# A change to a kernel

A Trainium2 kernel in raw Bass. Each change is traced through the code before it is run; then its result is given, and at the end why.

## The inputs

From the reference program:

~~~python
kernel_name = 'mk_xattn_ffn_d1_seqx_r8_db92a5'
~~~

The reference program's inputs, by name, type and shape:

~~~text
x: float32 [8, 128, 512]
ctx_4096: float32 [8, 128, 512]
L0_xattn_Wq: float32 [512, 4096]
L0_xattn_Wk: float32 [512, 512]
L0_xattn_Wv: float32 [512, 512]
L0_xattn_Wo: float32 [4096, 512]
L0_ffn_weight: float32 [512, 512]
L0_ffn_bias: float32 [512]
L0_ffn_gate_w: float32 [8, 512]
L0_ffn_in_channel_scale: float32 [8, 512]
L0_ffn_out_channel_scale: float32 [8, 512]
~~~

## The kernel

This version passes the check below. Parts that the changes do not touch are left out, as marked.

~~~python
import concourse.bass as bass
from concourse import mybir
from contextlib import ExitStack
HI, LO = 0, 1
TERMS = ((HI, HI), (HI, LO), (LO, HI))
def xattn_ffn(nc, x, ctx, wq, wk, wv, wo, ffn_w, ffn_b, gate_w, in_cs, out_cs, out):
    fp32 = mybir.dt.float32
    f32r = mybir.dt.float32r
    ALU = mybir.AluOpType
    ACT = mybir.ActivationFunctionType
    AX = mybir.AxisListType
    P = 128
    B, T, D = x.shape
    HC = D // P
    HEADS = wq.shape[1] // P
    G = wk.shape[1] // P
    QH = 4
    QUADS = HEADS // G // QH
    KEYS = 2 * T
    KC = KEYS // P
    E = gate_w.shape[0]
    HALF = 4
    NHALF = B // HALF
    UNITS = NHALF * QH
    PRE_UNITS = 2 * B + 2 * G * NHALF
    SCALE = float(P) ** -0.5
    EPS = 1e-5
    OS = 4
    LEAD = 3
    NB = KEYS // 32
    QB = P // 32
    es = ExitStack()
    with es:
        def sb(stack, name, shape, dt=fp32):
            return stack.enter_context(nc.sbuf_tensor(name, shape, dt))
        def sem(name):
            return es.enter_context(nc.semaphore(name))
        k_park = nc.dram_tensor("k_park", (G, P, B, 2, KEYS), fp32).ap()
        v_park = nc.dram_tensor("v_park", (G, P, B, 2, KC, P), fp32).ap()
        p_park = nc.dram_tensor("p_park", (4, QB, P, KC * QH * 32), fp32).ap()
        r_park = nc.dram_tensor("r_park", (4, QB, QH, 32), fp32).ap()
        xT = sb(es, "xT", [P, 2, HC, B * T], f32r)
# ... lines 43 to 64 left out
        with ExitStack() as pre:
            wv_pair = sb(pre, "wv_pair", [P, 2, HC, D], f32r)
            craw = sb(pre, "craw", [P, B, D])
            cT = sb(pre, "cT", [P, 2, HC, B * T], f32r)
            wk_pair = sb(pre, "wk_pair", [P, 2, HC, D], f32r)
            v_stage = sb(pre, "v_stage", [P, 2, G, 2, KC, P], f32r)
            k_stage = sb(pre, "k_stage", [P, 2, HALF, 2, QB, KC, 32], f32r)
        with ExitStack() as att:
            kg = sb(att, "kg", [P, B, 2, KEYS], f32r)
            vg = sb(att, "vg", [P, B, 2, KC, P], f32r)
            qT = sb(att, "qT", [P, 2, QH, B * T], f32r)
            wo_pair = sb(att, "wo_pair", [P, 2, QH, D], f32r)
            prob = sb(att, "prob", [P, 2, 2, KEYS])
            p_turned = sb(att, "p_turned", [P, 2, NB, QH, 32])
            p_high = sb(att, "p_high", [P, QB, KC, QH * 32], f32r)
            r_all = sb(att, "r_all", [P, 2, P * QH])
            p_low = sb(att, "p_low", [P, 2, QB, KC, QH * 32], f32r)
            oT = sb(att, "oT", [P, 2, QH, T], f32r)
            gbias = sb(att, "gbias", [P, 1])
# ... lines 84 to 91 left out
        sgnT = wq_pair[:, HI]
        z_pair = wq_pair[:, LO].rearrange("p (n s) (c t) -> p n s c t", n=2, c=HC)
        bank = [es.enter_context(nc.psum_tensor(f"bank{i}", [P, 512], fp32)) for i in range(8)]
        s_bank, t_bank, proj_bank = bank[0:2], bank[2:4], bank[6:8]
        av_bank, wo_bank = bank[4], bank[5]
        router_bank = t_bank * (B // 2)
        gmin = [bank_[:, 2 * P:2 * P + 1] for bank_ in router_bank]
        gexp = [bank_[:, 3 * P:3 * P + E] for bank_ in router_bank]
        oscale_bank = [proj_bank[0]] * B
        prod_bank = [proj_bank[1]] * (B - 3) + [wo_bank, s_bank[0]]
        last_prod = [s_bank[1], av_bank]
        x_in = [sem(f"x_in{b}") for b in range(B)]
        c_in = [sem(f"c_in{b}") for b in range(B)]
        wv_in = [sem(f"wv_in{c}") for c in range(HC)]
# ... lines 106 to 114 left out
        scales_hi, scales_ready, route3_zeroed = (
            sem("scales_hi"), sem("scales_ready"), sem("route3_zeroed"))
        wv_hi, wv_lo, wk_hi, wk_lo, wq_hi, wq_lo, wo_hi, wo_lo = (
            sem(n) for n in ("wv_hi", "wv_lo", "wk_hi", "wk_lo", "wq_hi", "wq_lo", "wo_hi", "wo_lo"))
        stats_ready, mv_ready, rstd_ready, rstd_step, y_ready = (
            sem(n) for n in ("stats_ready", "mv_ready", "rstd_ready", "rstd_step", "y_ready"))
        xt_ready, xt_hi, xt_lo, ct_ready, ct_hi, ct_lo = (
            sem(n) for n in ("xt_ready", "xt_hi", "xt_lo", "ct_ready", "ct_hi", "ct_lo"))
        proj_ready, proj_hi, proj_lo = sem("proj_ready"), sem("proj_hi"), sem("proj_lo")
        first_hi, first_lo = sem("first_hi"), sem("first_lo")
        s_ready, max_ready, exp_ready, turned, p_parked, p_in, r_parked, r_in = (
            [sem(f"{n}{p}") for p in range(2)]
            for n in ("s_ready", "max_ready", "exp_ready", "turned", "p_parked", "p_in", "r_parked",
                      "r_in"))
        rsum_ready, r_ready, o_scaled = sem("rsum_ready"), sem("r_ready"), sem("o_scaled")
        p_hi, p_lo, av_ready, o_hi, o_lo, wo_ready, wo_free, acc_ready = (
            sem(n) for n in ("p_hi", "p_lo", "av_ready", "o_hi", "o_lo", "wo_ready", "wo_free",
                             "acc_ready"))
        sgn_step, sgn_ready, sgnt_ready, sgnt_copied, gatet_ready, gatet_copied = (
            sem(n) for n in ("sgn_step", "sgn_ready", "sgnt_ready", "sgnt_copied", "gatet_ready",
                             "gatet_copied"))
        yt_ready, yt_copied, logit_ready, gmin_ready, gbias_ready, gexp_ready, route_ready = (
            sem(n) for n in ("yt_ready", "yt_copied", "logit_ready", "gmin_ready", "gbias_ready",
                             "gexp_ready", "route_ready"))
        gsum_ready, grec_ready, gfac_ready = (sem(n) for n in ("gsum_ready", "grec_ready", "gfac_ready"))
        routet_ready, routet_copied, iscale_ready, oscale_ready, oscale_copied = (
            sem(n) for n in ("routet_ready", "routet_copied", "iscale_ready", "oscale_ready",
                             "oscale_copied"))
        route_hi = sem("route_hi")
        z_ready, z_hi, z_lo, ffn_ready, scaled_ready, bias_added, out_ready = (
            sem(n) for n in ("z_ready", "z_hi", "z_lo", "ffn_ready", "scaled_ready", "bias_added",
                             "out_ready"))
        half_ready, half_scaled, half_out = sem("half_ready"), sem("half_scaled"), sem("half_out")
        block = es.enter_context(nc.Block())
        def count(g, per_quad, qd, k):
            return g * (QUADS * per_quad) + (per_quad * qd + k)
        def quad_after(g, qd, k):
            return (g, qd + k) if qd + k < QUADS else (g + 1, qd + k - QUADS)
        def step_after(g, qd, t, k):
            return (g, qd, t + k) if t + k < B else (*quad_after(g, qd, 1), t + k - B)
        def pairs(g, qd, t):
            return g * (QUADS * B // 2) + (B // 2 * qd + t // 2 + 1)
        def head_cols(h):
            return slice(h * P, (h + 1) * P)
        def steps(g, qd, k):
            return g * (QUADS * B) + (B * qd + k + 1)
        def open_loop(engine, *semaphores):
            for s in semaphores:
                engine.sem_inc(s, 1)
        @block.sync
        def _(sp):
            wq_v = wq.rearrange("(c p) n -> p c n", p=P)
            wo_v = wo.rearrange("(h p) n -> p h n", p=P)
            def words(pair):
                return pair.bitcast(fp32)
            def load_x(b):
                sp.dma_start(acc[:, b, :], x[b]).then_inc(x_in[b], 16)
            def load_c(b):
                sp.dma_start(craw[:, b, :], ctx[b]).then_inc(c_in[b], 16)
            def load_wq(g, quad, c):
                cols = bass.ds(g * (QUADS * QH * P) + quad * QH * P, QH * P)
                sp.dma_start(raw_a[:, c, :], wq_v[:, c, cols]).then_inc(wq_in, 16)
            def load_wo(g, quad, h):
                head = bass.ds(g * (QUADS * QH) + quad * QH + h, 1)
                sp.dma_start(raw_b[:, h, :], wo_v[:, head, :].rearrange("p a n -> p (a n)")
                             ).then_inc(wo_in, 16)
            def load_k(g, b):
                sp.dma_start(words(kg[:, b, :, :]), k_park[g, :, b, :, :]).then_inc(k_in[b], 16)
            def load_v(g, b):
                sp.dma_start(words(vg[:, b, :, :, :]), v_park[g, :, b, :, :, :]).then_inc(v_in[b], 16)
            load_c(0)
            for c in range(HC):
                if c == 2:
                    load_x(0)
                sp.dma_start(raw_a[:, c, :], wv[c * P:(c + 1) * P, :]).then_inc(wv_in[c], 16)
            for b in range(1, B):
                load_c(b)
                load_x(b)
                if b == 4:
                    sp.dma_start(raw_b[:, :, :], wk.rearrange("(c p) n -> p c n", p=P)
                                 ).then_inc(wk_in, 16)
            sp.dma_start(gate_raw[0:E, :], gate_w).then_inc(gate_in, 16)
            sp.dma_start(bias_b[:, :], ffn_b.rearrange("(a n) -> a n", a=1).broadcast_to((P, D))
                         ).then_inc(bias_in, 16)
            for b in range(B):
                sp.wait_ge(proj_lo, 2 * b + 2)
                sp.dma_start(v_park[:, :, b].rearrange("g p s c k -> p g (s c k)"),
                             words(v_stage[:, b % 2]).rearrange("p g s c k -> p g (s c k)")
                             ).then_inc(v_parked[b % 2], 16)
                if b == 3:
                    sp.wait_ge(wv_lo, HC)
                    for c in range(HC):
                        load_wq(0, 0, c)
            sp.wait_ge(wk_lo, HC)
            for h in range(QH):
                load_wo(0, 0, h)
            sp.wait_ge(xt_ready, B)
            for part, src in enumerate((in_cs, out_cs)):
                for r in range(3):
                    sp.dma_start(y[32 * r:32 * r + E, part, :], src).then_inc(scales_in, 16)
            for u in range(G * NHALF):
                g, half = divmod(u, NHALF)
                sp.wait_ge(proj_lo, 2 * B + 2 * u + 2)
                sp.dma_start(k_park[g, :, half * HALF:(half + 1) * HALF].rearrange(
                    "p b s k -> p (b s k)"), words(k_stage[:, u % 2]).rearrange("p b s j c k -> p (b s j c k)")
                    ).then_inc(k_parked[u % 2], 16)
                if u == 2:
                    sp.wait_ge(proj_ready, 2 * B)
                    sp.wait_ge(ct_ready, B)
                    for i in range(2):
# ... lines 225 to 236 left out
            for i in range(2):
                sp.wait_ge(v_parked[i], 16 * (B // 2))
                sp.wait_ge(k_parked[i], 16 * (G * NHALF // 2))
            sp.wait_ge(proj_ready, PRE_UNITS)
            def park_p(g, qd, t):
                for p in range(2):
                    sp.wait_ge(turned[p], steps(g, qd, t + 1))
                sp.dma_start(p_park[t % 4].rearrange("i (r j) e -> (i r) (j e)", j=QB),
                             p_turned[:, t % 2].rearrange("p k h q -> p (k h q)")
                             ).then_inc(p_parked[t % 2], 16)
                sp.wait_ge(r_ready, steps(g, qd, t + 1))
                for i in range(QB):
                    sp.dma_start(r_park[t % 4, i], r_turned[32 * i:32 * i + QH, t % 2]
                                 ).then_inc(r_parked[t % 2], 16)
            def fetch_p(g, qd, t, first=False):
                sp.wait_ge(p_parked[t % 2], 16 * pairs(g, qd, t))
                if not first:
                    sp.wait_ge(av_ready, steps(g, qd, t - 1))
                sp.dma_start(words(p_low[:, t % 2]).rearrange("p i c q -> p i (c q)"),
                             p_park[t % 4].rearrange("i p e -> p i e")).then_inc(p_in[t % 2], 16)
            def fetch_r(g, qd, t, first=False):
                sp.wait_ge(r_parked[t % 2], 16 * QB * pairs(g, qd, t))
                if not first:
                    sp.wait_ge(o_scaled, steps(g, qd, t - 2))
                sp.dma_start(r_all[:, t % 2],
                             r_park[t % 4].rearrange("(a i) h q -> a (i h q)", a=1).broadcast_to((P, P * QH))
                             ).then_inc(r_in[t % 2], 16)
# ... lines 264 to 268 left out
            def step(g, qd, t, last):
# ... lines 270 to 277 left out
                if not final:
                    for h in {1: (0, 1), 5: (2,), 6: (3,)}.get(t, ()):
                        sp.wait_ge(wo_lo, count(g, QH, qd, QH))
                        load_wo(*quad_after(g, qd, 1), h)
                    ng, nqd = quad_after(g, qd, 1)
                    for c in {2: (0, 1), 3: (2,), 4: (3,)}.get(t, ()):
                        sp.wait_ge(wq_lo, count(ng, QH, nqd, QH))
                        if last:
                            sp.dma_start(raw_a[:, c, :], ffn_w[c * P:(c + 1) * P, :]).then_inc(ffn_in[c], 16)
                        else:
                            load_wq(*quad_after(g, qd, 2), c)
                if qd == QUADS - 1 and not last:
# ... lines 290 to 294 left out
            def group(g, last):
                for qd in range(QUADS):
                    for t in range(B):
                        step(g, qd, t, last)
# ... lines 299 to 309 left out
        def _(pool):
# ... lines 311 to 316 left out
            pool.affine_select(out=ident[:, :], in_=ident[:, :], compare_op=ALU.not_equal, fill=1.0,
                               base=0, pattern=[[-1, P]], channel_multiplier=1
                               ).then_inc(const_ready, 1)
            def split_lo(pair, raw, c, hi_sem, hi_count, lo_sem):
                pool.wait_ge(hi_sem, hi_count)
                nc.gpsimd.tensor_tensor(pair[:, LO, c, :], raw[:, c, :], pair[:, HI, c, :],
                                        ALU.subtract).then_inc(lo_sem, 1)
            def make_rstd(i):
                sign = 1.0 if i < B else -1.0
# ... lines 326 to 348 left out
            def bias_add(b):
                pool.wait_ge(y_ready, B + b + 1)
                nc.gpsimd.tensor_tensor(acc[:, b], acc[:, b], bias_b[:, :], ALU.add
                                        ).then_inc(bias_added, 1)
            def ffn_add(b):
                pool.wait_ge(scaled_ready, b + 1)
                pool.wait_ge(bias_added, b + 1)
                nc.gpsimd.tensor_tensor(acc[:, b], acc[:, b], oscale[:, b % OS], ALU.add
                                        ).then_inc(out_ready, 1)
            def p_rest(g, qd, t):
                pool.wait_ge(p_hi, steps(g, qd, t + 1))
                part = p_low[:, t % 2].rearrange("p i c q -> p (i c q)")
                nc.gpsimd.tensor_tensor(part, part.bitcast(fp32),
                                        p_high[:, :].rearrange("p i c q -> p (i c q)"),
                                        ALU.subtract).then_inc(p_lo, 1)
            def wq_rest(g, qd, h):
                cols = head_cols(h)
                pool.wait_ge(wq_hi, count(g, QH, qd, h + 1))
                nc.gpsimd.tensor_tensor(wq_pair[:, LO, :, cols], raw_a[:, :, cols],
                                        wq_pair[:, HI, :, cols], ALU.subtract).then_inc(wq_lo, 1)
            def wo_rest(g, qd, h):
                pool.wait_ge(wo_hi, count(g, QH, qd, h + 1))
                nc.gpsimd.tensor_tensor(wo_pair[:, LO, h, :], raw_b[:, h, :], wo_pair[:, HI, h, :],
                                        ALU.subtract).then_inc(wo_lo, 1)
            def sgn(c):
                pool.wait_ge(ffn_in[c], 16)
                if c == 0:
                    pool.wait_ge(scales_ready, 1)
                else:
                    pool.wait_ge(sgn_ready, c)
                nc.gpsimd.tensor_scalar(y[:, 0], raw_a[:, c], 0.0, None, ALU.is_lt
                                        ).then_inc(sgn_step, 1)
                pool.wait_ge(sgn_step, 2 * c + 1)
                nc.gpsimd.tensor_scalar(raw_a[:, c], raw_a[:, c], 0.0, None, ALU.is_gt
                                        ).then_inc(sgn_step, 1)
                pool.wait_ge(sgn_step, 2 * c + 2)
                nc.gpsimd.tensor_tensor(raw_a[:, c], raw_a[:, c], y[:, 0], ALU.subtract
                                        ).then_inc(sgn_ready, 1)
            def step(g, qd, t, last):
                if t == 0:
                    for h in range(QH):
                        wo_rest(g, qd, h)
                p_rest(*step_after(g, qd, t, 1))
                if t >= B - 3 and not last:
                    wq_rest(*quad_after(g, qd, 2), t - (B - 3))
                if t == 1 and not (last and qd == QUADS - 1):
                    wq_rest(*quad_after(g, qd, 1), 3)
                if last and qd == QUADS - 2 and 3 <= t < 3 + HC:
                    sgn(t - 3)
            def final_step(t):
                g, qd = G - 1, QUADS - 1
                if t + 1 < B:
                    p_rest(g, qd, t + 1)
                make_rstd(B + t - 1)
                if t >= 2:
                    bias_add(t - 2)
                if t >= 4:
                    ffn_add(t - 4)
            def group(g, last):
                for qd in range(QUADS):
                    for t in range(B):
                        if last and qd == QUADS - 1 and t > 0:
                            final_step(t)
                        else:
                            step(g, qd, t, last)
            wq_rest(0, 1, 0)
# ... lines 415 to 426 left out
            pool.wait_ge(route_ready, B)
            bias_add(B - 1)
            ffn_add(B - 3)
            ffn_add(B - 2)
        @block.scalar
        def _(act):
            open_loop(act, *exp_ready, p_hi, o_hi)
            def copy(dst, src):
                return nc.scalar.activation(dst, src, ACT.Copy)
            def split_hi(pair, raw, c, sem_):
                copy(pair[:, HI, c, :], raw[:, c, :]).then_inc(sem_, 1)
            def xt_half(b):
                act.wait_ge(xt_ready, b + 1)
                copy(xT[:, HI, :, b * T:(b + 1) * T],
                     t_bank[0][:, :].rearrange("p (c t) -> p c t", c=HC)).then_inc(xt_hi, 1)
            def ct_half(b):
                act.wait_ge(ct_ready, b + 1)
                copy(cT[:, HI, :, b * T:(b + 1) * T],
                     t_bank[1][:, :].rearrange("p (c t) -> p c t", c=HC)).then_inc(ct_hi, 1)
            for c in range(HC):
                act.wait_ge(wv_in[c], 16)
                split_hi(wv_pair, raw_a, c, wv_hi)
                if c == 0:
                    ct_half(0)
            xt_half(0)
            for b in range(B):
                if b >= 2:
                    act.wait_ge(v_parked[b % 2], 16 * (b // 2))
                for kc in range(KC):
                    n = 2 * b + kc
                    if b + 1 < B:
                        (ct_half, xt_half)[kc](b + 1)
                    act.wait_ge(proj_ready, n + 1)
                    copy(v_stage[:, b % 2, :, HI, kc, :],
                         proj_bank[n % 2][:, :].rearrange("p (g d) -> p g d", g=G)
                         ).then_inc(proj_hi, 1)
                if b == 5:
                    act.wait_ge(wk_in, 16)
                    for c in range(HC):
                        split_hi(wk_pair, raw_b, c, wk_hi)
            act.wait_ge(gatet_ready, 1)
            copy(gateT[:, :, :], t_bank[0][:, 0:HC * E].rearrange("p (c e) -> p c e", c=HC)
                 ).then_inc(gatet_copied, 1)
            act.wait_ge(wq_in, 16 * HC)
            for c in range(HC):
                split_hi(wq_pair, raw_a, c, wq_hi)
            for u in range(G * NHALF):
                if 3 <= u < 6:
                    if u == 3:
                        act.wait_ge(scales_in, 96)
                        act.wait_ge(zeroed, 2)
                    rows = slice(32 * (u - 3), 32 * (u - 3) + E)
                    copy(scales[rows], y[rows]).then_inc(scales_hi, 1)
                if u >= 2:
                    act.wait_ge(k_parked[u % 2], 16 * (u // 2))
                for kc in range(KC):
                    n = 2 * B + 2 * u + kc
                    act.wait_ge(proj_ready, n + 1)
                    copy(k_stage[:, u % 2, :, HI, :, kc, :],
                         proj_bank[n % 2][:, :].rearrange("p (b r j) -> p b j r", b=HALF, j=QB)
                         ).then_inc(proj_hi, 1)
            for i in range(2):
                act.wait_ge(v_parked[i], 16 * (B // 2))
            def q_half(g, qd, u, first=False):
                half, h = divmod(u, QH)
                act.wait_ge(proj_ready, count(g, UNITS, qd, PRE_UNITS + u + 1))
                if not first:
                    act.wait_ge(s_ready[h // 2], steps(g, qd, HALF * (half + 1) - B))
                done = 0
                if first and u == QH - 1:
                    done = T
                    nc.scalar.activation(qT[:, HI, h, 0:T], proj_bank[u % 2][:, 0:T], ACT.Copy,
                                         scale=SCALE).then_inc(first_hi, 1)
                    act.wait_ge(first_lo, 1)
                nc.scalar.activation(qT[:, HI, h, half * 512 + done:(half + 1) * 512],
                                     proj_bank[u % 2][:, done:512], ACT.Copy, scale=SCALE
                                     ).then_inc(proj_hi, 1)
            def exps(g, qd, t, p, first=False):
                act.wait_ge(max_ready[p], steps(g, qd, t + 1))
                act.wait_ge(turned[p], steps(g, qd, t))
                if not first:
                    act.wait_ge(rsum_ready, steps(g, qd, t - 1))
                for j in range(2):
                    h = 2 * p + j
                    ins = nc.scalar.activation(prob[:, p, j], s_bank[p][:, j * KEYS:(j + 1) * KEYS],
                                               ACT.Exp, bias=nmax[:, p, j:j + 1],
                                               accum_out=esum[:, t % 2, h:h + 1])
                ins.then_inc(exp_ready[p], 1)
            def p_half(g, qd, t, first=False):
                act.wait_ge(p_in[t % 2], 16 * pairs(g, qd, t))
                if not first:
                    act.wait_ge(av_ready, steps(g, qd, t))
                    act.wait_ge(p_lo, steps(g, qd, t))
                copy(p_high[:, :].rearrange("p i c q -> p (i c q)"),
                     p_low[:, t % 2].bitcast(fp32).rearrange("p i c q -> p (i c q)")).then_inc(p_hi, 1)
            def wq_half(g, qd, h):
                cols = head_cols(h)
                if h == 0:
                    act.wait_ge(wq_in, 16 * count(g, HC, qd, HC))
                act.wait_ge(proj_ready, count(g, UNITS, qd, PRE_UNITS + QH + h + 1 - UNITS))
                copy(wq_pair[:, HI, :, cols], raw_a[:, :, cols]).then_inc(wq_hi, 1)
            def wo_half(g, qd, h):
                if h == 0:
                    act.wait_ge(wo_in, 16 * count(g, QH, qd, QH))
                if h < QH - 1:
                    act.wait_ge(wo_free, count(g, QH - 1, qd, h + 1))
                else:
                    act.wait_ge(wo_ready, steps(g, qd, 0))
                split_hi(wo_pair, raw_b, h, wo_hi)
            def o_half(g, qd, t):
                act.wait_ge(o_scaled, steps(g, qd, t))
                act.wait_ge(wo_ready, steps(g, qd, t))
                copy(oT[:, HI].rearrange("p h (i q) -> p h i q", i=QB),
                     av_bank[:, :].rearrange("p (i h q) -> p h i q", i=QB, h=QH)).then_inc(o_hi, 1)
            def sgn_copy(c):
                act.wait_ge(sgnt_ready, c + 1)
                copy(sgnT[:, c, :], proj_bank[c % 2][:, :]).then_inc(sgnt_copied, 1)
            def routet_copy(b):
                act.wait_ge(routet_ready, b + 1)
                act.wait_ge(oscale_ready, b)
                copy(routeT[:, :], router_bank[b][:, 0:T]).then_inc(routet_copied, 1)
            def oscale_copy(b):
                act.wait_ge(oscale_ready, b + 1)
                if b >= OS:
                    act.wait_ge(out_ready, b - OS + 1)
                act.wait_ge(gfac_ready, b + 1)
                nc.scalar.activation(oscale[:, b % OS], oscale_bank[b][:, :], ACT.Copy,
                                     scale=gfac[:, b:b + 1]).then_inc(oscale_copied, 1)
            def z_half(b):
                act.wait_ge(z_ready, b + 1)
                if b >= 2:
                    act.wait_ge(ffn_ready, b - 1)
                copy(z_pair[:, b % 2, HI], router_bank[b][:, :].rearrange("p (c t) -> p c t", c=HC)
                     ).then_inc(z_hi, 1)
            def yt_copy(b):
                act.wait_ge(yt_ready, b + 1)
                if b >= 2:
                    act.wait_ge(z_ready, b - 1)
                    act.wait_ge(logit_ready, b - 1)
                copy(yT[:, b % 2], router_bank[b][:, :].rearrange("p (c t) -> p c t", c=HC)
                     ).then_inc(yt_copied, 1)
            def gate_exp(b):
                act.wait_ge(gbias_ready, b + 1)
                nc.scalar.activation(gexp[b], router_bank[b][:, 0:E], ACT.Exp, bias=gbias[:, :],
                                     scale=rstd[:, B + b:B + b + 1]).then_inc(gexp_ready, 1)
# ... lines 572 to 592 left out
            def ffn_norm(b):
                i = B + b
                if b == 0:
                    act.wait_ge(sgn_ready, HC)
                elif b >= 2:
                    act.wait_ge(yt_ready, b - 1)
                act.wait_ge(mv_ready, i + 1)
                nc.scalar.activation(y[:, i % 2], acc[:, b, :], ACT.Identity, bias=mv[:, i, 0:1],
                                     scale=-1.0).then_inc(y_ready, 1)
# ... lines 602 to 626 left out
            def group(g, last):
                for qd in range(QUADS):
                    for t in range(B):
                        if last and qd == QUADS - 1 and t > 0:
                            final_step(t)
                        else:
                            step(g, qd, t, last)
            for u in range(QH):
# ... lines 635 to 661 left out
        @block.vector
        def _(dve):
            open_loop(dve, *max_ready, rsum_ready, r_ready, *turned, o_lo, acc_ready)
            def subtract(dst, a, b):
                return nc.vector.tensor_tensor(dst, a, b, ALU.subtract)
            def layer_stats(i, b):
                nc.vector.bn_stats(stats[:, i % 2], acc[:, b, :]).then_inc(stats_ready, 1)
                dve.wait_ge(stats_ready, i + 1)
                nc.vector.bn_aggr(mv[:, i], stats[:, i % 2]).then_inc(mv_ready, 1)
            def layer_norm(i, b):
                dve.wait_ge(rstd_ready, 2 * i + 2)
                nc.vector.tensor_scalar(y[:, i % 2], acc[:, b, :], mv[:, i, 0:1], rstd[:, i:i + 1],
                                        ALU.subtract, ALU.mult).then_inc(y_ready, 1)
            def xt_rest(b):
                dve.wait_ge(xt_hi, b + 1)
                part = xT[:, :, :, b * T:(b + 1) * T]
                subtract(part[:, LO], t_bank[0][:, :].rearrange("p (c t) -> p c t", c=HC),
                         part[:, HI]).then_inc(xt_lo, 1)
            def ct_rest(b):
                dve.wait_ge(ct_hi, b + 1)
                part = cT[:, :, :, b * T:(b + 1) * T]
                subtract(part[:, LO], t_bank[1][:, :].rearrange("p (c t) -> p c t", c=HC),
                         part[:, HI]).then_inc(ct_lo, 1)
            ct_rest(0)
            dve.wait_ge(x_in[0], 16)
            layer_stats(0, 0)
            for c in range(HC):
                dve.wait_ge(wv_hi, c + 1)
                subtract(wv_pair[:, LO, c, :], raw_a[:, c, :], wv_pair[:, HI, c, :]
                         ).then_inc(wv_lo, 1)
            layer_norm(0, 0)
            dve.wait_ge(x_in[1], 16)
            layer_stats(1, 1)
            xt_rest(0)
            layer_norm(1, 1)
            for b in range(B):
                for kc in range(KC):
                    n = 2 * b + kc
                    if b + 1 < B:
                        (ct_rest, xt_rest)[kc](b + 1)
                    if b + 2 < B:
                        if kc == 0:
                            dve.wait_ge(x_in[b + 2], 16)
                            layer_stats(b + 2, b + 2)
                        else:
                            dve.wait_ge(xt_ready, b + 1)
                            layer_norm(b + 2, b + 2)
                    dve.wait_ge(proj_hi, n + 1)
                    subtract(v_stage[:, b % 2, :, LO, kc, :],
                             proj_bank[n % 2][:, :].rearrange("p (g d) -> p g d", g=G),
                             v_stage[:, b % 2, :, HI, kc, :]).then_inc(proj_lo, 1)
            for u in range(G * NHALF):
                if u == 6:
                    dve.wait_ge(scales_hi, 3)
                    subtract(scales[32:32 + E], y[32:32 + E], scales[32:32 + E]).then_inc(scales_ready, 1)
                for kc in range(KC):
                    n = 2 * B + 2 * u + kc
                    dve.wait_ge(proj_hi, n + 1)
                    subtract(k_stage[:, u % 2, :, LO, :, kc, :],
                             proj_bank[n % 2][:, :].rearrange("p (b r j) -> p b j r", b=HALF, j=QB),
                             k_stage[:, u % 2, :, HI, :, kc, :]).then_inc(proj_lo, 1)
            def q_rest(g, qd, u, first=False):
                half, h = divmod(u, QH)
                done = 0
                if first and u == QH - 1:
                    done = T
                    dve.wait_ge(first_hi, 1)
                    nc.vector.scalar_tensor_tensor(qT[:, LO, h, 0:T], proj_bank[u % 2][:, 0:T], SCALE,
                                                   qT[:, HI, h, 0:T], ALU.mult, ALU.subtract
                                                   ).then_inc(first_lo, 1)
                dve.wait_ge(proj_hi, count(g, UNITS, qd, PRE_UNITS + u + 1))
                cols = slice(half * 512 + done, (half + 1) * 512)
                nc.vector.scalar_tensor_tensor(qT[:, LO, h, cols], proj_bank[u % 2][:, done:512], SCALE,
                                               qT[:, HI, h, cols], ALU.mult, ALU.subtract
                                               ).then_inc(proj_lo, 1)
            def row_max(g, qd, t, p):
                dve.wait_ge(s_ready[p], steps(g, qd, t + 1))
                nc.vector.tensor_reduce(nmax[:, p], s_bank[p][:, :].rearrange(
                    "p (h k) -> p h k", h=2), AX.X, ALU.max, negate=True).then_inc(max_ready[p], 1)
            def row_recip(g, qd, t, first=False):
                for p in range(2):
                    dve.wait_ge(exp_ready[p], steps(g, qd, t + 1))
                nc.vector.reciprocal(rsum[:, t % 2, 0:QH], esum[:, t % 2]).then_inc(rsum_ready, 1)
                dve.wait_ge(rsum_ready, steps(g, qd, t + 1))
                if not first:
                    dve.wait_ge(r_parked[t % 2], 16 * QB * (pairs(g, qd, t) - 1))
                nc.vector.transpose(r_turned[:, t % 2], rsum[:, t % 2]).then_inc(r_ready, 1)
            def turn(g, qd, t, p, first=False):
                dve.wait_ge(exp_ready[p], steps(g, qd, t + 1))
                if not first:
                    dve.wait_ge(p_parked[t % 2], 16 * pairs(g, qd, t) - 16)
                nc.vector.transpose(
                    p_turned[:, t % 2, :, 2 * p:2 * p + 2, :].rearrange("p k h q -> p h k q"),
                    prob[:, p].rearrange("p h (k e) -> p h k e", e=32)).then_inc(turned[p], 1)
            def accumulate(g, qd, t):
                dve.wait_ge(wo_ready, steps(g, qd, t + 1))
                nc.vector.tensor_tensor(acc[:, t], wo_bank[:, :], acc[:, t], ALU.add
                                        ).then_inc(acc_ready, 1)
            def o_scale(g, qd, t):
                dve.wait_ge(av_ready, steps(g, qd, t + 1))
                dve.wait_ge(r_in[t % 2], 16 * pairs(g, qd, t))
                nc.vector.tensor_tensor(av_bank[:, :], av_bank[:, :], r_all[:, t % 2], ALU.mult
                                        ).then_inc(o_scaled, 1)
            def o_rest(g, qd, t):
                dve.wait_ge(o_hi, steps(g, qd, t + 1))
                subtract(oT[:, LO].rearrange("p h (i q) -> p h i q", i=QB),
                         av_bank[:, :].rearrange("p (i h q) -> p h i q", i=QB, h=QH),
                         oT[:, HI].rearrange("p h (i q) -> p h i q", i=QB)).then_inc(o_lo, 1)
            def ffn_stats(b):
                dve.wait_ge(acc_ready, steps(G - 1, QUADS - 1, b + 1))
                layer_stats(B + b, b)
            def z_make(b):
                dve.wait_ge(iscale_ready, b + 1)
                nc.vector.tensor_tensor(router_bank[b][:, :], router_bank[b][:, :],
                                        yT[:, b % 2].rearrange("p c t -> p (c t)"), ALU.mult
                                        ).then_inc(z_ready, 1)
            def z_rest(b):
                dve.wait_ge(z_hi, b + 1)
                subtract(z_pair[:, b % 2, LO],
                         router_bank[b][:, :].rearrange("p (c t) -> p c t", c=HC),
                         z_pair[:, b % 2, HI]).then_inc(z_lo, 1)
            def gate_max(b):
                dve.wait_ge(logit_ready, b + 1)
                nc.vector.tensor_reduce(gmin[b], router_bank[b][:, 0:E], AX.X, ALU.min
                                        ).then_inc(gmin_ready, 1)
                dve.wait_ge(gmin_ready, b + 1)
                dve.wait_ge(rstd_ready, 2 * (B + b) + 2)
                if b >= 1:
                    dve.wait_ge(gexp_ready, b)
                nc.vector.tensor_scalar(gbias[:, :], gmin[b], rstd[:, B + b:B + b + 1], -1.0, ALU.mult,
                                        ALU.mult).then_inc(gbias_ready, 1)
            def gate_route(b):
                dve.wait_ge(gexp_ready, b + 1)
                if b >= 1:
                    dve.wait_ge(routet_ready, b)
                blocks = route3[:, :].bitcast(f32r).rearrange("p (r e) -> p r e", r=4)
                nc.vector.tensor_scalar(blocks[:, 0:2, 0:E],
                                        gexp[b].unsqueeze(1).to_broadcast([P, 2, E]),
                                        1.0, None, ALU.mult).then_inc(route_hi, 1)
                nc.vector.tensor_reduce(gsum[:, :], gexp[b], AX.X, ALU.add).then_inc(gsum_ready, 1)
                dve.wait_ge(route_hi, b + 1)
                subtract(blocks[:, 2, 0:E], gexp[b], blocks[:, 0, 0:E]).then_inc(route_ready, 1)
            def gate_factor(b):
                dve.wait_ge(gsum_ready, b + 1)
                nc.vector.reciprocal(grec[:, :], gsum[:, :]).then_inc(grec_ready, 1)
                dve.wait_ge(grec_ready, b + 1)
                nc.vector.tensor_scalar(gfac[:, b:b + 1], grec[:, :], grec[:, :],
                                        rstd[:, B + b:B + b + 1], ALU.mult, ALU.mult
                                        ).then_inc(gfac_ready, 1)
            def ffn_scale(b):
                dve.wait_ge(ffn_ready, b + 1)
                dve.wait_ge(oscale_copied, b + 1)
                nc.vector.tensor_tensor(oscale[:, b % OS], prod_bank[b][:, :], oscale[:, b % OS], ALU.mult
                                        ).then_inc(scaled_ready, 1)
            def last_out(b, i):
                cols = slice(i * (D // 2), (i + 1) * (D // 2))
                dve.wait_ge(half_ready, i + 1)
                dve.wait_ge(oscale_copied, b + 1)
                product = last_prod[i][:, 0:D // 2]
                nc.vector.tensor_tensor(product, product, oscale[:, b % OS, cols], ALU.mult
                                        ).then_inc(half_scaled, 1)
                dve.wait_ge(half_scaled, i + 1)
                dve.wait_ge(bias_added, B)
                nc.vector.tensor_tensor(acc[:, b, cols], product, acc[:, b, cols], ALU.add
                                        ).then_inc(half_out, 1)
# ... lines 827 to 839 left out
            def final_step(t):
                g, qd = G - 1, QUADS - 1
                if t + LEAD < B:
# ... lines 843 to 853 left out
                    if t == 1:
                        ffn_stats(t - 1)
                else:
                    z_make(t - 3)
                    accumulate(g, qd, t - 1)
# ... lines 859 to 877 left out
            def group(g, last):
                for qd in range(QUADS):
                    if last and qd == QUADS - 1:
                        dve.wait_ge(route3_zeroed, 1)
                    for t in range(B):
                        if last and qd == QUADS - 1 and t > 0:
                            final_step(t)
                        else:
                            step(g, qd, t, last)
            dve.wait_ge(zeroed, 3)
# ... lines 888 to 920 left out
        def _(pe):
            open_loop(pe, *s_ready, av_ready, wo_ready)
            pe.sem_inc(wo_free, QH - 1)
            def product(dst, left, right, chunks, landing=None, ahead={}):
                n = 0
                for i, (a, b) in enumerate(((HI, HI), (LO, HI), (HI, LO))):
                    if i in ahead:
                        ahead[i]()
                    for c in range(chunks):
                        if landing and i != 1:
                            pe.wait_ge(landing[b], c + 1)
                        last = nc.tensor.matmul(dst, left(a, c), right(b, c), start=(n == 0),
                                                stop=(n == 3 * chunks - 1))
                        n += 1
                return last
            def xt_transpose(b):
                pe.wait_ge(y_ready, b + 1)
                pe.wait_ge(xt_lo, b)
                for c in range(HC):
                    last = nc.tensor.transpose(t_bank[0][:, c * T:(c + 1) * T],
                                               y[:, b % 2, c * P:(c + 1) * P], ident[:, :])
                last.then_inc(xt_ready, 1)
            def ct_transpose(b):
                pe.wait_ge(c_in[b], 16)
                pe.wait_ge(ct_lo, b)
                for c in range(HC):
                    last = nc.tensor.transpose(t_bank[1][:, c * T:(c + 1) * T],
                                               craw[:, b, c * P:(c + 1) * P], ident[:, :])
                last.then_inc(ct_ready, 1)
            pe.wait_ge(const_ready, 2)
            ct_transpose(0)
            for b in range(B):
                for kc, (src, lo_sem) in enumerate(((cT, ct_lo), (xT, xt_lo))):
                    n = 2 * b + kc
                    if n < 2:
                        pe.wait_ge((ct_hi, xt_hi)[n], 1)
                    else:
                        pe.wait_ge(lo_sem, b + 1)
                    if n >= 2:
                        pe.wait_ge(proj_lo, n - 1)
                    product(proj_bank[n % 2][:, :],
                            lambda s, c: src[:, s, c, b * T:(b + 1) * T],
                            lambda s, c: wv_pair[:, s, c, :], HC,
                            (wv_hi, wv_lo) if n == 0 else None,
                            {0: {1: lambda: pe.wait_ge(ct_lo, 1)},
                             1: {1: lambda: pe.wait_ge(xt_lo, 1)}}.get(n, {})
                            ).then_inc(proj_ready, 1)
                    if n == 0:
                        xt_transpose(0)
                    if b + 1 < B:
                        (ct_transpose, xt_transpose)[kc](b + 1)
            pe.wait_ge(gate_in, 16)
            pe.wait_ge(xt_lo, B)
            for c in range(HC):
                last = nc.tensor.matmul(t_bank[0][:, c * E:(c + 1) * E],
                                        gate_raw[0:E, c * P:(c + 1) * P], ident[0:E, 0:E],
                                        start=True, stop=True)
            last.then_inc(gatet_ready, 1)
            pe.wait_ge(wk_lo, HC)
            for u in range(G * NHALF):
                g, half = divmod(u, NHALF)
                for kc, src in enumerate((cT, xT)):
                    n = 2 * B + 2 * u + kc
                    pe.wait_ge(proj_lo, n - 1)
                    product(proj_bank[n % 2][:, :],
                            lambda s, c: wk_pair[:, s, c, g * P:(g + 1) * P],
                            lambda s, c: src[:, s, c, half * 512:(half + 1) * 512], HC
                            ).then_inc(proj_ready, 1)
            def q_unit(g, qd, u, first=False):
                half, h = divmod(u, QH)
                if half == 0:
                    pe.wait_ge(wq_lo, count(g, QH, qd, QH if first else h + 1))
                pe.wait_ge(proj_lo, count(g, UNITS, qd, PRE_UNITS + u - 1))
                product(proj_bank[u % 2][:, :],
                        lambda s, c: wq_pair[:, s, c, h * P:(h + 1) * P],
                        lambda s, c: xT[:, s, c, half * 512:(half + 1) * 512], HC
                        ).then_inc(proj_ready, 1)
            def scores(g, qd, t, p):
                if g == 0 and qd == 0 and t == 0 and p == 1:
                    pe.wait_ge(proj_lo, PRE_UNITS + QH - 1)
                    pe.wait_ge(first_lo, 1)
                elif t % HALF == 0:
                    pe.wait_ge(proj_lo, count(g, UNITS, qd, PRE_UNITS + QH * (t // HALF) + 2 * p + 2))
                if qd == 0 and p == 0:
                    pe.wait_ge(k_in[t], 16 * (g + 1))
                pe.wait_ge(exp_ready[p], steps(g, qd, t))
                for j in range(2):
                    h = 2 * p + j
                    last = product(s_bank[p][:, j * KEYS:(j + 1) * KEYS],
                                   lambda s, c: qT[:, s, h, t * T:(t + 1) * T],
                                   lambda s, c: kg[:, t, s, :], 1)
                last.then_inc(s_ready[p], 1)
            def attend(g, qd, t):
# ... lines 1014 to 1017 left out
                pe.wait_ge(p_hi, steps(g, qd, t + 1))
                for vs, ps in ((HI, p_high), (LO, p_high), (HI, p_low[:, t % 2])):
                    if n == 2 * KC:
                        pe.wait_ge(p_lo, steps(g, qd, t + 1))
                    for kc in range(KC):
                        last = nc.tensor.matmul(av_bank[:, :], vg[:, t, vs, kc, :], ps[:, :, kc, :],
                                                start=(n == 0), stop=(n == 3 * KC - 1))
                        n += 1
                last.then_inc(av_ready, 1)
# ... lines 1027 to 1043 left out
            def sgn_transpose(c):
                pe.wait_ge(sgn_ready, HC)
                if c >= 2:
                    pe.wait_ge(sgnt_copied, c - 1)
                else:
                    pe.wait_ge(proj_lo, count(G - 1, UNITS, QUADS - 1, PRE_UNITS + UNITS))
                for r in range(HC):
                    last = nc.tensor.transpose(proj_bank[c % 2][:, r * P:(r + 1) * P],
                                               raw_a[:, r, c * P:(c + 1) * P], ident[:, :])
                last.then_inc(sgnt_ready, 1)
            def y_transpose(b):
                pe.wait_ge(y_ready, B + b + 1)
                if b >= 2:
                    pe.wait_ge(z_lo, b - 1)
                for c in range(HC):
                    last = nc.tensor.transpose(router_bank[b][:, c * T:(c + 1) * T],
                                               y[:, b % 2, c * P:(c + 1) * P], ident[:, :])
                last.then_inc(yt_ready, 1)
            def logits(b):
                pe.wait_ge(yt_copied, b + 1)
                for c in range(HC):
                    last = nc.tensor.matmul(router_bank[b][:, 0:E], yT[:, b % 2, c, :],
                                            gateT[:, c, :], start=(c == 0), stop=(c == HC - 1))
                last.then_inc(logit_ready, 1)
            def route_transpose(b):
                pe.wait_ge(route_ready, b + 1)
                nc.tensor.transpose(router_bank[b][:, 0:T], route3[:, :], ident[:, :]
                                    ).then_inc(routet_ready, 1)
            def channel_scales(b):
# ... lines 1073 to 1082 left out
                nc.tensor.matmul(oscale_bank[b][:, :], routeT[:, :], scales[:, 1, :], start=True,
                                 stop=True).then_inc(oscale_ready, 1)
            def ffn_product(b, parts=(HI, LO)):
                for s in parts:
                    if s == LO:
# ... lines 1088 to 1150 left out
            def group(g, last):
                for qd in range(QUADS):
                    for t in range(B):
                        if last and qd == QUADS - 1 and t > 0:
                            final_step(t)
                        else:
                            step(g, qd, t, last)
# ... lines 1158 to 1182 left out
_INS = ["x", "ctx_4096", "L0_xattn_Wq", "L0_xattn_Wk", "L0_xattn_Wv", "L0_xattn_Wo", "L0_ffn_weight",
        "L0_ffn_bias", "L0_ffn_gate_w", "L0_ffn_in_channel_scale", "L0_ffn_out_channel_scale"]
def kernel(**inputs):
# ... lines 1186 to 1190 left out
    for name in _INS:
        a = np.ascontiguousarray(inputs[name])
        arrays[f"in_{name}"] = a
        args.append(nc.dram_tensor(f"in_{name}", a.shape, mybir.dt.from_np(a.dtype),
                                   kind="ExternalInput").ap())
    args.append(nc.dram_tensor("out_y", arrays["in_x"].shape, mybir.dt.float32,
# ... lines 1197 to 1201 left out
~~~

## The check

Each version is built for the chip and then run in the instruction-level simulator with its race detector on. The run must end, and the outputs must be finite and agree with the reference within bounds. A version can fail by a data race, a semaphore race, a deadlock, NaN or inf, wrong values, a read of memory that it has not written, or a refusal by the build. The simulator fills memory that was never written with NaN and refuses most reads of bytes that still belong to an earlier tile.

## Change 1, to the kernel above

~~~diff
--- before.py
+++ after.py
@@ -145,6 +145,8 @@
             sem(n) for n in ("z_ready", "z_hi", "z_lo", "ffn_ready", "scaled_ready", "bias_added",
                              "out_ready"))
         half_ready, half_scaled, half_out = sem("half_ready"), sem("half_scaled"), sem("half_out")
+        v_units = [(0, 0), (1, 0), (0, 1), (1, 1)] + [(b, kc) for b in range(2, B) for kc in range(KC)]
+        position = {unit: n for n, unit in enumerate(v_units)}
         block = es.enter_context(nc.Block())
         def count(g, per_quad, qd, k):
             return g * (QUADS * per_quad) + (per_quad * qd + k)
@@ -184,10 +186,11 @@
                 sp.dma_start(words(vg[:, b, :, :, :]), v_park[g, :, b, :, :, :]).then_inc(v_in[b], 16)
             load_c(0)
             for c in range(HC):
-                if c == 2:
-                    load_x(0)
                 sp.dma_start(raw_a[:, c, :], wv[c * P:(c + 1) * P, :]).then_inc(wv_in[c], 16)
-            for b in range(1, B):
+            load_c(1)
+            load_x(0)
+            load_x(1)
+            for b in range(2, B):
                 load_c(b)
                 load_x(b)
                 if b == 4:
@@ -197,7 +200,7 @@
             sp.dma_start(bias_b[:, :], ffn_b.rearrange("(a n) -> a n", a=1).broadcast_to((P, D))
                          ).then_inc(bias_in, 16)
             for b in range(B):
-                sp.wait_ge(proj_lo, 2 * b + 2)
+                sp.wait_ge(proj_lo, max(position[b, kc] for kc in range(KC)) + 1)
                 sp.dma_start(v_park[:, :, b].rearrange("g p s c k -> p g (s c k)"),
                              words(v_stage[:, b % 2]).rearrange("p g s c k -> p g (s c k)")
                              ).then_inc(v_parked[b % 2], 16)
@@ -448,19 +451,17 @@
                 split_hi(wv_pair, raw_a, c, wv_hi)
                 if c == 0:
                     ct_half(0)
-            xt_half(0)
-            for b in range(B):
-                if b >= 2:
+            ct_half(1)
+            for n, (b, kc) in enumerate(v_units):
+                if kc == 0 and b >= 2:
                     act.wait_ge(v_parked[b % 2], 16 * (b // 2))
-                for kc in range(KC):
-                    n = 2 * b + kc
-                    if b + 1 < B:
-                        (ct_half, xt_half)[kc](b + 1)
-                    act.wait_ge(proj_ready, n + 1)
-                    copy(v_stage[:, b % 2, :, HI, kc, :],
-                         proj_bank[n % 2][:, :].rearrange("p (g d) -> p g d", g=G)
-                         ).then_inc(proj_hi, 1)
-                if b == 5:
+                if n + 2 < len(v_units):
+                    nb, nkc = v_units[n + 2]
+                    (ct_half, xt_half)[nkc](nb)
+                act.wait_ge(proj_ready, n + 1)
+                copy(v_stage[:, b % 2, :, HI, kc, :],
+                     proj_bank[n % 2][:, :].rearrange("p (g d) -> p g d", g=G)).then_inc(proj_hi, 1)
+                if (b, kc) == (5, 1):
                     act.wait_ge(wk_in, 16)
                     for c in range(HC):
                         split_hi(wk_pair, raw_b, c, wk_hi)
@@ -683,33 +684,35 @@
                 subtract(part[:, LO], t_bank[1][:, :].rearrange("p (c t) -> p c t", c=HC),
                          part[:, HI]).then_inc(ct_lo, 1)
             ct_rest(0)
-            dve.wait_ge(x_in[0], 16)
-            layer_stats(0, 0)
             for c in range(HC):
                 dve.wait_ge(wv_hi, c + 1)
                 subtract(wv_pair[:, LO, c, :], raw_a[:, c, :], wv_pair[:, HI, c, :]
                          ).then_inc(wv_lo, 1)
+                if c == 1:
+                    dve.wait_ge(x_in[0], 16)
+                    layer_stats(0, 0)
+            ct_rest(1)
             layer_norm(0, 0)
             dve.wait_ge(x_in[1], 16)
             layer_stats(1, 1)
-            xt_rest(0)
-            layer_norm(1, 1)
-            for b in range(B):
-                for kc in range(KC):
-                    n = 2 * b + kc
-                    if b + 1 < B:
-                        (ct_rest, xt_rest)[kc](b + 1)
-                    if b + 2 < B:
-                        if kc == 0:
-                            dve.wait_ge(x_in[b + 2], 16)
-                            layer_stats(b + 2, b + 2)
-                        else:
-                            dve.wait_ge(xt_ready, b + 1)
-                            layer_norm(b + 2, b + 2)
-                    dve.wait_ge(proj_hi, n + 1)
-                    subtract(v_stage[:, b % 2, :, LO, kc, :],
-                             proj_bank[n % 2][:, :].rearrange("p (g d) -> p g d", g=G),
-                             v_stage[:, b % 2, :, HI, kc, :]).then_inc(proj_lo, 1)
+            for n, (b, kc) in enumerate(v_units):
+                if n + 2 < len(v_units):
+                    nb, nkc = v_units[n + 2]
+                    (ct_rest, xt_rest)[nkc](nb)
+                if n == 0:
+                    layer_norm(1, 1)
+                row = n // 2 + 1
+                if n >= 2 and row < B:
+                    if n % 2 == 0:
+                        dve.wait_ge(x_in[row], 16)
+                        layer_stats(row, row)
+                    else:
+                        dve.wait_ge(xt_ready, row - 1)
+                        layer_norm(row, row)
+                dve.wait_ge(proj_hi, n + 1)
+                subtract(v_stage[:, b % 2, :, LO, kc, :],
+                         proj_bank[n % 2][:, :].rearrange("p (g d) -> p g d", g=G),
+                         v_stage[:, b % 2, :, HI, kc, :]).then_inc(proj_lo, 1)
             for u in range(G * NHALF):
                 if u == 6:
                     dve.wait_ge(scales_hi, 3)
@@ -949,26 +952,24 @@
                 last.then_inc(ct_ready, 1)
             pe.wait_ge(const_ready, 2)
             ct_transpose(0)
-            for b in range(B):
-                for kc, (src, lo_sem) in enumerate(((cT, ct_lo), (xT, xt_lo))):
-                    n = 2 * b + kc
-                    if n < 2:
-                        pe.wait_ge((ct_hi, xt_hi)[n], 1)
-                    else:
-                        pe.wait_ge(lo_sem, b + 1)
-                    if n >= 2:
-                        pe.wait_ge(proj_lo, n - 1)
-                    product(proj_bank[n % 2][:, :],
-                            lambda s, c: src[:, s, c, b * T:(b + 1) * T],
-                            lambda s, c: wv_pair[:, s, c, :], HC,
-                            (wv_hi, wv_lo) if n == 0 else None,
-                            {0: {1: lambda: pe.wait_ge(ct_lo, 1)},
-                             1: {1: lambda: pe.wait_ge(xt_lo, 1)}}.get(n, {})
-                            ).then_inc(proj_ready, 1)
-                    if n == 0:
-                        xt_transpose(0)
-                    if b + 1 < B:
-                        (ct_transpose, xt_transpose)[kc](b + 1)
+            for n, (b, kc) in enumerate(v_units):
+                src, lo_sem = ((cT, ct_lo), (xT, xt_lo))[kc]
+                if n == 0:
+                    pe.wait_ge(ct_hi, 1)
+                else:
+                    pe.wait_ge(lo_sem, b + 1)
+                if n >= 2:
+                    pe.wait_ge(proj_lo, n - 1)
+                product(proj_bank[n % 2][:, :],
+                        lambda s, c: src[:, s, c, b * T:(b + 1) * T],
+                        lambda s, c: wv_pair[:, s, c, :], HC,
+                        (wv_hi, wv_lo) if n == 0 else None,
+                        {1: lambda: pe.wait_ge(ct_lo, 1), 2: lambda: ct_transpose(1)}
+                        if n == 0 else {}
+                        ).then_inc(proj_ready, 1)
+                if n + 2 < len(v_units):
+                    nb, nkc = v_units[n + 2]
+                    (ct_transpose, xt_transpose)[nkc](nb)
             pe.wait_ge(gate_in, 16)
             pe.wait_ge(xt_lo, B)
             for c in range(HC):
~~~

### Trace

1. Hunks in order.
   - Set-up: adds `v_units` and `position`, with no memory.
   - Sync loads: `load_x(0)` moves behind the four `wv` chunks, then `load_c(1)`, `load_x(0)`, `load_x(1)`. Touches `c_in`, `x_in`, `craw`, `acc`.
   - Sync park: the `proj_lo` threshold comes from `position`; touches `v_stage`, `v_park`, `v_parked`.
   - Scalar: `ct_half(1)` replaces `xt_half(0)`, and the loop walks `v_units`, looking two units ahead. Touches `ct_hi`, `xt_hi`, `proj_hi`, `cT`, `xT`, `v_stage`.
   - Vector: statistics, `ct_rest(1)`, norms and the unit loop are reordered, with `row = n // 2 + 1`. Touches `mv_ready`, `y`, `y_ready`, `ct_lo`, `xt_lo`, `proj_lo`.
   - Tensor: the loop walks `v_units`, and `ct_transpose(1)` sits inside the first product. Touches `t_bank`, `proj_bank`, `ct_ready`, `xt_ready`, `proj_ready`.

2. Sizes. `KEYS = 2 * T` with T = 128 gives KC = 2; a 512-wide half over HALF = 4 rows agrees, and the c/t split of a 512-column bank gives HC = 4. B is 8 by the shape of `x`; only B > 2 matters for the early units. `v_units` is n=0 (0,0), n=1 (1,0), n=2 (0,1), n=3 (1,1), n=4 (2,0), n=5 (2,1), n=6 (3,0), n=7 (3,1), up to n=15 (7,1).

3. Sync loads. Does any engine need x row 0 before `wv` is in, in a way that blocks `wv`? The sync queue has no wait before these loads, so all are issued. Each row has its own semaphore, so a reordered landing confuses no count. Closed.

4. Sync park. Row 0 has positions 0 and 2, threshold 3; row 1 has 1 and 3, threshold 4; row 2 has 4 and 5, threshold 6; row 7 has 15, threshold 16. The Vector engine increments `proj_lo` once per unit in `v_units` order, so 3 covers both halves of `v_stage[:, 0]`, and each subtract follows its Scalar copy through `proj_hi`. On reuse, Scalar waits `v_parked[b % 2]` at 16 when b = 2, kc = 0, before the first write of that slot. Closed for these accesses.

5. Tensor, n=0. `ct_transpose(0)`, then `pe.wait_ge(ct_hi, 1)`. The (HI,HI) pass takes `wv_hi` chunk by chunk; before i=1 comes `ct_lo` 1; before i=2 `ct_transpose(1)` waits `c_in[1]` and `ct_lo` 1, then writes `t_bank[1]`. Does this disturb the open accumulation in `proj_bank[0]`? That group lives in bank 6 and the transpose in bank 3; the Trainium skill's PSUM page says a first matmul clears bits only in its own bank. Both readers of the old `t_bank[1]` are finished: `ct_lo` 1 comes from the subtract, which itself waited for `ct_hi` 1. No loss there.

6. The first product's i=2 pass waits `wv_lo` up to 4. Vector runs `ct_rest(0)`, then the four chunk subtracts, with `x_in[0]` and `layer_stats(0, 0)` after chunk 1. Only a DMA and its own `stats_ready` hold it. Scalar gives the four `wv_hi` without needing anything beyond `ct_ready` 1. The product ends, and `proj_ready` is 1.

7. Next, Vector `ct_rest(1)` needs `ct_hi` 2, from Scalar `ct_half(1)`, which needs `ct_ready` 2, given in step 5. `layer_norm(0, 0)` needs `rstd_ready` 2 from `make_rstd`, whose body is partly left out; its input `mv_ready` 1 is there. `y_ready` becomes 1, then `layer_stats(1, 1)`.

8. Vector n=0: looks at `v_units[2]` = (0,1), so `xt_rest(0)` waits `xt_hi` 1. Tensor issues `xt_transpose(0)` after product 0, needing `y_ready` 1, and Scalar `xt_half(0)` follows. It is satisfied. Then `layer_norm(1, 1)` makes `y_ready` 2, and the unit closes with `proj_lo` 1.

9. n=1: Tensor waits `ct_lo` 2, met; product 1 goes to bank 7, then `xt_transpose(1)` wants `y_ready` 2 and `xt_lo` 1, both met. Scalar `xt_half(1)`, Vector `xt_rest(1)` bring `xt_lo` 2. `if n >= 2` is false, so no norm is made. `proj_lo` is 2.

10. n=2: Tensor waits `xt_lo` 1 and `proj_lo` 1, then `ct_transpose(2)` with `ct_lo` 2. Vector runs `ct_rest(2)`, then row = 2//2+1 = 2, even, `layer_stats(2, 2)`, then the subtract; `proj_lo` is 3. The `y_ready` value is still 2.

11. n=3: is `y` row 2 normalised before its transpose is awaited? The Vector iteration begins with `(ct_rest, xt_rest)[nkc](nb)` for `v_units[5]` = (2,1), that is `xt_rest(2)`: `dve.wait_ge(xt_hi, 3)`. The norm of row 2 sits below it: row = 3//2+1 = 2, n odd, `layer_norm(row, row)`. What gives `xt_hi` 3?
   - Scalar at n=3 calls `xt_half(2)`: `act.wait_ge(xt_ready, 3)`.
   - Tensor after product 3 calls `xt_transpose(2)`: `pe.wait_ge(y_ready, b + 1)`, so 3.
   - `y_ready` 3 can come only from the third norm, which is `layer_norm(2, 2)`, behind the wait in Vector's own program order.

12. Could another source lift these counts? The Vector `open_loop` list is `max_ready`, `rsum_ready`, `r_ready`, `turned`, `o_lo`, `acc_ready`; neither `y_ready` nor the `xt` semaphores appear in it or in the Scalar and Tensor lists. The printed `ffn_norm` increments `y_ready`, but Scalar issues it far later and is itself held at `xt_half(2)`. In the replaced code n=3 normed row 3 and row 2 had been normed at n=1 (`layer_norm(b + 2, b + 2)` with b=0); the new index gives each norm two units later. So the cycle is Vector → Scalar → Tensor → Vector.

13. Does anything break before the stop? `t_bank[0]` is rewritten by `xt_transpose(1)` only after `xt_lo` 1; bank 6 is rewritten at n=2 after `proj_lo` 1, and bank 7 at n=3 after `proj_lo` 2. Product 1 reads `wv_pair` after all eight chunk waits of product 0 on the same engine. `y[:, 1]` is first written by `layer_norm(1, 1)` and read after `y_ready` 2. No unordered pair shows up in the printed lines.

14. Later units repeat the pattern: n=5 awaits `xt_rest(3)` before `layer_norm(3, 3)`, but they are never reached. Sync meanwhile stops at the row 1 park, needing `proj_lo` 4, while the count stays at 3.

15. Weighing. The cycle in steps 11 and 12 rests on printed waits and holds on every schedule, however fast the loads or Pool are. No race or unwritten read was found ahead of it. The forecast is a run that stops with Vector on `xt_hi` 3, Scalar on `xt_ready` 3 and Tensor on `y_ready` 3.

Verdict before the run: it deadlocks (chance of passing: 2 in 100).

### Result

The version deadlocked.

~~~text
DeadlockException: Deadlock detected!
simulate(): machine quiescent with 20 timeline(s) still parked — deadlock:
  core 0 I-1342: parked on SemWait { wait: SyncWait { sync_type: semaphore, id: 165, ant_name: Some("mv_ready"), wait_mode: sem_ge_imm, wait_value: Some(4), wait_reg: None }, receive_overhead_ns: 35 }
  core 0 I-1835: parked on SemWait { wait: SyncWait { sync_type: semaphore, id: 169, ant_name: Some("xt_ready"), wait_mode: sem_ge_imm, wait_value: Some(3), wait_reg: None }, receive_overhead_ns: 8 }
[cut]
~~~

## Trying a fix

Steps 11 and 12 found it: `xt_ready` 3 is Scalar's `xt_half(2)`. `mv_ready` 4 is likely Pool's `make_rstd(3)`, starved because `layer_stats(3, 3)` never runs. The repair restores the row index to `n // 2 + 2` from unit 0; the message's other waits are cut.

~~~diff
--- before.py
+++ after.py
@@ -702,6 +702,6 @@
                 if n == 0:
                     layer_norm(1, 1)
-                row = n // 2 + 1
-                if n >= 2 and row < B:
+                row = n // 2 + 2
+                if row < B:
                     if n % 2 == 0:
                         dve.wait_ge(x_in[row], 16)
~~~

Unit 0 now takes statistics of row 2 and unit 1 norms it, before `xt_rest(2)` at unit 3; each later row follows likewise, ending with row 7 at unit 11. The wait for `xt_ready` at `row - 1` still guards each `y` slot. `layer_norm(1, 1)` stays ahead of row 2. The remaining risk is a fault in the reordered first units, or in left-out lines, that the stop hid. None appears in the printed waits, so a pass is likely. Chance of passing: 93 in 100.

The patched version passed the check.

The run confirms that the shifted row index closes the stop and that no further fault shows; the patched version was not run on a chip. It cures the fault and keeps the new loads and unit order. It gives up only the later statistics and norms: unit 0 again waits for `x_in[2]` before its subtract. Moving the norm above the `xt_rest` lookahead would also break the cycle by the printed waits, untested. Naming Pool's `make_rstd(3)` guessed at left-out lines.

## Why change 1 failed

The rule comes from the code: each engine meets its waits in program order, so a norm that a lookahead wait needs through other engines must stand ahead of that wait. Before the change, row `b + 2` was normed at unit `2 * b + 1`, two units before its `xt_rest`. The Trainium skill's page on debugging hangs names an unsatisfiable set of semaphore waits as a cause, so a chip would hang too (not run).

The trace in hindsight. Step 11 decided it, by asking whether row 2 is normalised before its transpose is awaited; step 12 ruled out another source for the counts, and its comparison with the replaced loop holds. Step 6 leaves out that Scalar also waits on `wv_in[c]`, which the loads of step 3 meet. The message bears out one of the three waits that step 15 forecast; the other two are not in the printed part. Its `mv_ready` line fits step 10, where `layer_stats(2, 2)` is the third and last statistic made. Step 7 leaned on the partly left-out `make_rstd`. The failing run reported no race before its stop, in line with step 13, and the patched version's pass shows that the stop hid no further fault that the check catches.

To carry over. When a software-pipelined loop is re-indexed, tabulate per iteration which row each producer makes and which row each lookahead wait needs. Where a producer stands below a wait that depends on it through other engines, the row that the wait needs must have been made in an earlier iteration or before the loop.
